# A change to a kernel

A Trainium2 kernel in raw Bass. Each change is traced through the code before it is run; then its result is given, and at the end why.

## The inputs

From the reference program:

~~~python
kernel_name = 'mk_decoder_preln_d1_seqx_r8_d394b6'
~~~

The reference program's inputs, by name, type and shape:

~~~text
x: float32 [4, 512, 128]
ctx_1024: float32 [4, 154, 128]
L0_attn_gamma: float32 []
L0_xattn_Wq: float32 [128, 128]
L0_xattn_bq: float32 [128]
L0_xattn_Wk: float32 [128, 128]
L0_xattn_bk: float32 [128]
L0_xattn_Wv: float32 [128, 128]
L0_xattn_bv: float32 [128]
L0_xattn_Wo: float32 [128, 128]
L0_xattn_bo: float32 [128]
L0_ffn_router_w: float32 [8, 128]
L0_ffn_router_b: float32 [8]
L0_ffn_expert_w: float32 [8, 128, 128]
L0_ffn_expert_b: float32 [8, 128]
~~~

## The kernel

This version passes the check below. Parts that the changes do not touch are left out, as marked.

~~~python
import concourse.bass as bass
from concourse import mybir
from contextlib import ExitStack
B, S, D = 4, 512, 128
J = 154
H = 16
DK = D // H
E = 8
P = 128
T = S // P
JM = P
JT = J - JM
JP = JM + 32
G = 4
R = H // G
PAIRS = H // 2
HALF = P // 2
EPS = 1e-5
QSCALE = float(DK) ** -0.5
K_PART = (0, 1, 2, 0, 1, 0)
Q_PART = (0, 0, 0, 1, 1, 2)
COPY = len(K_PART)
ROWS = DK * COPY
AUG = 2 * ROWS
MAXROW = AUG + 3
COPIES = 3 * E
RW, BQ, BK, RB, BV, BO = 0, E, E + 1, E + 2, 2 * E + 2, 2 * E + 2 + D
ROWS_END = BO + D
ORDER = {
    "sync": """
        keys:0 query:0 more_keys:0 mT:0 stats1:1 query:1 divide:0.0 mT:1 stats1:2 query:2 divide:1.0 mT:2
        stats1:3 store:0 query:3 store:1 divide:2.0 mT:3 store:2 store:3
    """,
    "gpsimd": """
        rstd1:0 weights:0 rstd2:0 rstd1:1 rstd2:1 rstd1:2 rstd3:0 rstd2:2 rstd1:3 rstd3:1 rstd2:3 rstd3:2
        rstd3:3
    """,
    "scalar": """
        y1T:0 keys:0 dist:0 soft:0.0 soft:0.1 soft:0.2 probs:0.0 soft:0.3 probs:0.1 probs:0.2 probs:0.3 y2T:0
        query:0 y1T:1 dist:1 soft:1.0 soft:1.1 probs:1.0 soft:1.2 soft:1.3 probs:1.1 probs:1.2 probs:1.3 mT:0
        scores:0.0 scores:0.1 scores:0.2 scores:0.3  scores:0.4 y2T:1 scores:0.5 query:1  scores:0.6 y1T:2
        scores:0.7  values:0.1 dist:2 soft:2.0 soft:2.1 soft:2.2 scores:0.8 scores:0.9 soft:2.3
         probs:2.0 probs:2.1 values:0.3 probs:2.2 probs:2.3 aoT:0 mT:1 y3T:0 scores:1.0 scores:1.1 scores:1.2 scores:1.3
         scores:1.4 mask:0 y2T:2 scores:1.5 query:2  y1T:3 scores:1.6 dist:3 scores:1.7
         fT:0 soft:3.0 scores:1.8 scores:1.9  soft:3.1 values:1.1 values:1.3 probs:3.0
        soft:3.2 probs:3.1 soft:3.3 aoT:1 probs:3.2 probs:3.3 mT:2 y3T:1 scores:2.0 scores:2.1 scores:2.2 mask:1 y2T:3 query:3
        scores:2.3  scores:2.4 scores:2.5  scores:2.6 scores:2.7 fT:1  scores:2.8
        scores:2.9  values:2.1 values:2.3 aoT:2 y3T:2 mT:3 mask:2 scores:3.0 scores:3.1 scores:3.2 scores:3.3
        scores:3.4 scores:3.5  scores:3.6 scores:3.7  scores:3.8 scores:3.9
        fT:2 values:3.1 values:3.3 aoT:3 y3T:3 mask:3 fT:3
    """,
    "vector": """
        stats1:0 y1:0 weights:0 dist:0 rowmax:0 keys:0 weights:0.1 keys:0.1 stats1:1 gather:0 y2:0 y1:1 query:0 dist:1 rowmax:1
        maxima:0.0 maxima:0.1 maxima:0.2 maxima:0.3 maxima:0.4 maxima:0.5 maxima:0.6 maxima:0.7 maxima:0.8
        maxima:0.9 maxima:0.10 mcat:0 gather:1 y2:1 stats1:2 y1:2 query:1 dist:2 divide:0.0 rowmax:2 maxima:1.0
        maxima:1.1 maxima:1.2 maxima:1.3 maxima:1.4 maxima:1.5 maxima:1.6 maxima:1.7 maxima:1.8 divide:0.1
        maxima:1.9 maxima:1.10 mcat:1 wo:0 stats1:3 y3:0 gather:2 route:0 y2:2 select:0.0 select:0.1 y1:3
        select:0.2 select:0.3 query:2 select:0.4 select:0.5 select:0.6 select:0.7 dist:3 maxima:2.0 maxima:2.1
        maxima:2.2 rowmax:3 maxima:2.3 maxima:2.4 maxima:2.5 store:0 maxima:2.6 maxima:2.7 divide:1.0 divide:1.1
        maxima:2.8 maxima:2.9 wo:1 maxima:2.10 mcat:2 y3:1 gather:3 route:1 y2:3 select:1.0 select:1.1
        select:1.2 select:1.3 select:1.4 select:1.5 query:3 select:1.6 select:1.7 maxima:3.0 maxima:3.1
        maxima:3.2 maxima:3.3 store:1 maxima:3.4 maxima:3.5 divide:2.0 divide:2.1 maxima:3.6 maxima:3.7 wo:2
        maxima:3.8 maxima:3.9 y3:2 maxima:3.10 mcat:3 route:2 select:2.0 select:2.1 select:2.2 select:2.3
# ... lines 64 to 94 left out
WARM = {
# ... lines 96 to 99 left out
def walk(engine, steps):
    for item in ORDER[engine].split():
        name, _, at = item.partition(":")
        b, _, k = at.partition(".")
        steps[name](int(b), int(k or 0))
def program(nc, x, gamma, ctxT_in, proj, rows, expert_w, expert_b, q_aug, k_aug, spread_rows, out):
    F32, BF16 = mybir.dt.float32, mybir.dt.bfloat16
    ALU, ACT, AX = mybir.AluOpType, mybir.ActivationFunctionType, mybir.AxisListType
    with ExitStack() as stack:
        def sb(name, shape, dtype=F32):
            return stack.enter_context(nc.sbuf_tensor(name, shape, dtype))
        def sem(name):
            return stack.enter_context(nc.semaphore(name))
        bank = [stack.enter_context(nc.psum_tensor(f"bank{i}", [P, S], F32)) for i in range(8)]
        ST = bank[0:2]
        MX = bank[2:4]
        YV = bank[4]
        YM = bank[5]
        A0 = bank[6]
        A1 = bank[7]
        ident = sb("ident", [P, P])
        ident16 = sb("ident16", [P, P], BF16)
        ones16 = sb("ones16", [P, P], BF16)
        idle = sb("idle", [P, S], BF16)
        zero = sb("zero", [P, 1])
        warm = sb("warm", [P, 1])
        minus_half = sb("minus_half", [P, T])
        earlier = sb("earlier", [P, E, E])
# ... lines 128 to 130 left out
        sgn = sb("sgn", [P, 1])
        nsgn = sb("nsgn", [P, 1])
        wT = sb("wT", [P, 4, P])
        cols = sb("cols", [P, ROWS_END])
        rwT = cols[:, RW:RW + E]
# ... lines 136 to 140 left out
        ewT = sb("ewT", [P, E, P])
# ... lines 142 to 145 left out
        ebias = sb("ebias", [P, P], BF16)
# ... lines 147 to 160 left out
        y1 = sb("y1", [P, T, D])
        y1T = sb("y1T", [P, S])
# ... lines 163 to 166 left out
        snsq = sb("snsq", [P, T])
        sqp = sb("sqp", [P, T, P], BF16)
        sqT = sb("sqT", [P, S], BF16)
        rm = sb("rm", [P, T])
        rma = sb("rma", [P, T])
        nrb = sb("nrb", [P, T])
# ... lines 173 to 181 left out
        y2 = sb("y2", [P, T, D])
        y2T = sb("y2T", [P, S])
# ... lines 184 to 192 left out
        PT_RING = 2 * G
        pt = sb("pt", [P, PT_RING, S])
        ptail = sb("ptail", [P, G, S])
        pvs = sb("pvs", [P, 2, S])
        rd2 = sb("rd2", [P, T, PAIRS])
        ao = sb("ao", [P, T, P])
        aoT = sb("aoT", [P, S])
        x2 = sb("x2", [P, 2, T, D])
# ... lines 201 to 204 left out
        y3 = sb("y3", [P, T, D])
        y3T = sb("y3T", [P, S])
        lg = sb("lg", [P, T, E])
# ... lines 208 to 210 left out
        maskp = sb("maskp", [P, T, P], BF16)
        maskT16 = sb("maskT16", [P, S], BF16)
        spread = sb("spread", [P, E, P], BF16)
        ym = sb("ym", [P, E, S])
        fT = sb("fT", [P, S])
        ob = sb("ob", [P, 2, T, D])
        k_scratch = nc.dram_tensor("k_scratch", [B, P, COPY, JP], BF16, kind="Internal").ap()
        q_scratch = nc.dram_tensor("q_scratch", [P, COPY, S], BF16, kind="Internal").ap()
        m_scratch = nc.dram_tensor("m_scratch", [3 * 2, PAIRS * S], BF16, kind="Internal").ap()
# ... lines 220 to 234 left out
        dist_ps, rm_ready, w_relu, rowmax = sem("dist_ps"), sem("rm_ready"), sem("w_relu"), sem("rowmax")
        p_ready, pT_ps, pT_sb, self_ps = sem("p_ready"), sem("pT_ps"), sem("pT_sb"), sem("self_ps")
        x1_ready, x1b_ready = sem("x1_ready"), sem("x1b_ready")
        y2T_ps, y2T_sb, q_ps, qf_ready = sem("y2T_ps"), sem("y2T_sb"), sem("q_ps"), sem("qf_ready")
# ... lines 239 to 242 left out
        nd_ps, ao_ready, ao_ps, aoT_sb, wo_ps, x2_ready = (
            sem("nd_ps"), sem("ao_ready"), sem("ao_ps"), sem("aoT_sb"), sem("wo_ps"), sem("x2_ready"))
        y3T_ps, y3T_sb, lg_ps, mask_ready, mask_ps, mask_sb = (
            sem("y3T_ps"), sem("y3T_sb"), sem("lg_ps"), sem("mask_ready"), sem("mask_ps"), sem("mask_sb"))
        f_ps, fT_sb, fT_ps, out_ready = sem("f_ps"), sem("fT_sb"), sem("fT_ps"), sem("out_ready")
        act_own, dve_own, pool_own = sem("act_own"), sem("dve_own"), sem("pool_own")
        def own(engine, semaphore):
            n = [0]
            def done(ins):
                n[0] += 1
                ins.then_inc(semaphore, 1)
            def settle():
                engine.wait_ge(semaphore, n[0])
            return done, settle
        def tile(t):
            return slice(t * P, (t + 1) * P)
        def col16(tensor):
            return tensor[:, :].bitcast(BF16)
        GROUP = S // J
        GROUPS = -(-T * H // GROUP)
        MAX_GROUPS = [range(g, min(g + 2, GROUPS)) for g in range(0, GROUPS, 2)]
        ITEMS = R * G + G
        def maxima_fill(b, g):
            return b * GROUPS + E * max(0, b - 1) + g
        def spread_fill(b, e):
            return min(b + 2, B) * GROUPS + E * b + e
        PARTS = [(i, i + 1) for i in range(0, ITEMS, 2)]
        RUNS = ((0, 3), (3, 2), (5, 1))
        ONE = 16
        W_LOADS = 2
        block = stack.enter_context(nc.Block())
        @block.sync
        def _(sp):
            def load(dst, src, s):
                sp.dma_start(dst, src).then_inc(s, ONE)
# ... lines 278 to 292 left out
            def write_keys(b):
                for r, n in RUNS:
                    load(k_scratch[b][:, r:r + n, :], kpart[:, 0:n, b, :], k_out)
            def stack_keys(stacks, b, s_in):
                for s in range(2):
                    load(stacks[s * ROWS:(s + 1) * ROWS, s, :, :],
                         k_scratch[b].rearrange("(a s c) k j -> s (c k) a j", s=2, c=DK)[s], s_in)
            def stats1(b, _):
                if b >= 1:
                    sp.wait_ge(k_out, 3 * B * ONE)
                    sp.wait_ge(mx_free, maxima_fill(b - 1, GROUPS))
                    stack_keys(kA, b, kA_in)
            def keys(b, _):
                sp.wait_ge(k_ready, 1)
                write_keys(0)
                sp.wait_ge(k_out, 3 * ONE)
                sp.wait_ge(kaug_in, 2 * ONE)
                stack_keys(kA, 0, kA_in)
                stack_keys(kB, 0, kB_in)
            def more_keys(b, _):
                for b in range(1, B):
                    write_keys(b)
            def query(b, _):
                for part, (got, (r, n)) in enumerate(zip((q_hi, q_mid, q_lo), RUNS)):
                    sp.wait_ge(got, b + 1)
                    load(q_scratch[:, r:r + n, :], qpart[:, part, :].unsqueeze(1).broadcast_to([P, n, S]), q_out)
                if b == 0:
                    sp.wait_ge(qaug_in, 2 * ONE)
                if b >= 2:
                    sp.wait_ge(st_ps, (b - 1) * ITEMS)
                sp.wait_ge(q_out, 3 * ONE * (b + 1))
                for s in range(2):
                    load(qs[s * ROWS:(s + 1) * ROWS, b % 2, :, :],
                         q_scratch.rearrange("(a s c) k n -> s (c k) a n", s=2, c=DK)[s], qs_in)
            def divide(b, f):
                if f == 0 and b + 1 < B:
                    sp.wait_ge(st_ps, (b + 1) * ITEMS)
                    stack_keys(kB, b + 1, kB_in)
            def mT_(b, _):
                sp.wait_ge(mT_sb, b + 1)
                load(m_scratch.rearrange("r (a n) -> (r a) n", n=S), mT[:, :], m_out)
                sp.wait_ge(m_out, ONE * (b + 1))
                load(qs[MAXROW:MAXROW + 6, b % 2, :, :].rearrange("p a n -> p (a n)"), m_scratch, m_in)
            def store(b, _):
                sp.wait_ge(out_ready, b + 1)
                load(out[b].rearrange("(t p) d -> p t d", p=P), ob[:, b % 2], stored[b % 2])
# ... lines 339 to 343 left out
        def _(pool):
# ... lines 345 to 355 left out
            g.memset(zero[:, :], 0.0).then_inc(consts, 1)
            pool.wait_ge(consts, 5)
            pool.wait_ge(gamma_in, ONE)
            done(g.tensor_scalar(gam2[:, :], gam[:, :], 2.0, 1.0, ALU.mult, ALU.mult))
            done(g.tensor_scalar(gneg[:, :], gam[:, :], -float(D), 1.0, ALU.mult, ALU.mult))
            done(g.tensor_scalar(rd1[:, 0:1], gam[:, :], 0.0, None, ALU.is_lt))
            settle()
            g.tensor_scalar(sgn[:, :], rd1[:, 0:1], 2.0, -1.0, ALU.mult, ALU.add).then_inc(gamma_ready, 1)
            g.tensor_scalar(nsgn[:, :], rd1[:, 0:1], -2.0, 1.0, ALU.mult, ALU.add).then_inc(gamma_ready, 1)
            pool.wait_ge(gamma_ready, 2)
            def norm(i, b, mv, ve, rs):
                pool.wait_ge(stats[i], b + 1)
                done(g.tensor_scalar(ve[:, :], mv[:, :, 1], EPS, 1.0, ALU.add, ALU.mult))
                settle()
                g.tensor_tensor(rs[:, :], ve[:, :], minus_half[:, :], ALU.pow).then_inc(rstd[i], 1)
            def rstd1(b, _):
                norm(0, b, mv1, ve1, rs1)
                pool.wait_ge(rstd[0], b + 1)
                if b >= 1:
                    pool.wait_ge(rowmax, b)
                    pool.wait_ge(w_relu, T * b)
                    pool.wait_ge(sqT_ps, b)
                done(g.tensor_tensor(nsr[:, :], rs1[:, :], rs1[:, :], ALU.mult))
                settle()
                done(g.tensor_tensor(nst[:, :], nsr[:, :], mv1[:, :, 1], ALU.mult))
                settle()
                done(g.tensor_scalar(nsq[:, :], nst[:, :], gneg[:, :], 1.0, ALU.mult, ALU.mult))
                settle()
                done(g.tensor_scalar(snsq[:, :], nsq[:, :], sgn[:, :], 1.0, ALU.mult, ALU.mult))
# ... lines 385 to 392 left out
                g.tensor_copy(sqp[:, :, 2], nst[:, :]).then_inc(sq_ready, 1)
            def weights(b, _):
                pool.wait_ge(weights_in, W_LOADS * ONE)
                pool.wait_ge(expert_in, 3 * ONE)
                g.tensor_scalar(bqs[:, :], bqc[:, :], QSCALE, 1.0, ALU.mult, ALU.mult).then_inc(bqs_ready, 1)
                done(g.memset(earlier[:, :, :], 1.0))
                done(g.memset(maskp[:, :, :], 0.0))
# ... lines 400 to 417 left out
                settle()
                g.tensor_tensor(ebias[0:COPIES, :], ebsum[:, 0, :], ebpart[:, 2, :], ALU.add).then_inc(bias_ready, 1)
            def rstd2(b, _):
                norm(1, b, mv2, ve2, rs2)
                if b == 0:
                    pool.wait_ge(weights_in, W_LOADS * ONE)
                if b >= 2:
                    pool.wait_ge(x2_ready, b - 1)
                pool.wait_ge(x1_ready, b + 1)
                g.tensor_tensor(x1b[:, b % 2], x1[:, :, :], bob[:, :].unsqueeze(1).broadcast_to([P, T, D]),
                                ALU.add).then_inc(x1b_ready, 1)
            def rstd3(b, _):
                norm(2, b, mv3, ve3, rs3)
            walk("gpsimd", {"rstd1": rstd1, "weights": weights, "rstd2": rstd2, "rstd3": rstd3})
        @block.scalar
        def _(act):
# ... lines 434 to 436 left out
            def y1T_(b, _):
                if b == 0:
                    act.wait_ge(gamma_ready, 2)
                act.wait_ge(y1T_ps, b + 1)
                copy(y1T[:, :], A0[:, :]).then_inc(y1T_sb, 1)
                nc.scalar.activation(y1Tg[:, :], A0[:, :], ACT.Copy, scale=gam2[:, :]).then_inc(y1T_sb, 1)
                act.wait_ge(sqT_ps, b + 1)
                copy(sqT[:, :], col16(A1)[:, 0:S]).then_inc(y1T_sb, 1)
            def dist(b, _):
                for t in range(T):
                    act.wait_ge(rm_ready, T * b + t + 1)
                    if b >= 1:
                        act.wait_ge(pT_ps, T * (b - 1) + t + 1)
                    nc.scalar.activation(w[:, t, :], (A0, A1)[t % 2][:, :], ACT.Relu, bias=snsq[:, t:t + 1],
                                         scale=sgn[:, :]).then_inc(w_relu, 1)
            def soft(b, t):
                act.wait_ge(rowmax, b + 1)
                act.wait_ge(w_relu, T * b + t + 1)
                if b >= 1:
                    act.wait_ge(x1_ready, b)
                nc.scalar.activation(w[:, t, :], w[:, t, :], ACT.Exp, bias=nrb[:, t:t + 1], scale=sgn[:, :],
                                     accum_out=den[:, t:t + 1]).then_inc(p_ready, 1)
            def probs(b, t):
                act.wait_ge(pT_ps, T * b + t + 1)
                if b >= 1:
                    act.wait_ge(self_ps, b)
                copy(pT[:, t, :, :], (A0, A1)[t % 2][:, :].rearrange("p (u i) -> p u i", u=T)).then_inc(pT_sb, 1)
            def keys(b, _):
                act.wait_ge(setup_ps, 1)
                act.wait_ge(weights_in, W_LOADS * ONE)
                for i in range(2):
                    nc.scalar.activation(kf[:, 2 * i:2 * i + 2, :],
                                         (ST[1], MX[0])[i][:, 0:2 * J].rearrange("p (b j) -> p b j", b=2),
                                         ACT.Identity, bias=bkc[:, :]).then_inc(setup_sb, 1)
            def y2T_(b, _):
                act.wait_ge(y2T_ps, b + 1)
                copy(y2T[:, :], A1[:, :]).then_inc(y2T_sb, 1)
            def query(b, _):
                act.wait_ge(q_ps, b + 1)
                if b == 0:
                    act.wait_ge(bqs_ready, 1)
                if b >= 1:
                    act.wait_ge(q_out, 3 * ONE * b)
                    act.wait_ge(q_lo, b)
                nc.scalar.activation(qf[:, :], A0[:, :], ACT.Identity, bias=bqs[:, :],
                                     scale=QSCALE).then_inc(qf_ready, 1)
                act.wait_ge(qf_ready, b + 1)
                copy(qpart[:, 0, :], qf[:, :]).then_inc(q_hi, 1)
            def mT_(b, _):
                act.wait_ge(mT_ps, b + 1)
                if b >= 1:
                    act.wait_ge(m_out, ONE * b)
                copy(mT[:, :], col16(MX[0])[0:3 * H, 0:S]).then_inc(mT_sb, 1)
            def scores(b, part):
                for i in PARTS[part]:
# ... lines 492 to 503 left out
            def values(b, k):
                if k % 2:
                    act.wait_ge(pv_ps, b * R + k + 1)
                    if b >= 1:
                        act.wait_ge(nd_ps, 2 * b)
                    copy(pvs[:, k // 2, :], YV[:, :]).then_inc(pvs_sb, 1)
            def aoT_(b, _):
                act.wait_ge(ao_ps, b + 1)
                copy(aoT[:, :], YM[:, :]).then_inc(aoT_sb, 1)
            def y3T_(b, _):
                act.wait_ge(y3T_ps, b + 1)
                if b >= 1:
                    act.wait_ge(mx_free, spread_fill(b - 1, E))
                copy(y3T[:, :], YM[:, :]).then_inc(y3T_sb, 1)
            def mask(b, _):
                act.wait_ge(mask_ps, b + 1)
                if b >= 1:
                    act.wait_ge(f_ps, b)
                copy(maskT16[:, :], col16(YM)[:, 0:S]).then_inc(mask_sb, 1)
            def fT_(b, _):
                act.wait_ge(f_ps, b + 1)
                copy(fT[:, :], YM[:, :]).then_inc(fT_sb, 1)
            walk("scalar", {"y1T": y1T_, "dist": dist, "soft": soft, "probs": probs, "keys": keys,
                  "y2T": y2T_, "query": query, "mT": mT_, "scores": scores, "values": values, "aoT": aoT_,
                  "y3T": y3T_, "mask": mask, "fT": fT_})
        @block.vector
        def _(dve):
            done, settle = own(dve, dve_own)
            v = nc.vector
            v.memset(idle[:, :], 1.0).then_inc(idle_set, 1)
            def stats_of(i, src, st, mv):
                for t in range(T):
                    done(v.bn_stats(st[:, t, :], src(t)))
                settle()
                for t in range(T):
                    last = v.bn_aggr(mv[:, t, :], st[:, t, :])
                last.then_inc(stats[i], 1)
            def normalise(i, b, src, mv, rs, y):
                dve.wait_ge(stats[i], b + 1)
                dve.wait_ge(rstd[i], b + 1)
                for t in range(T):
                    last = v.tensor_scalar(y[:, t, :], src(t), mv[:, t, 0:1], rs[:, t:t + 1], ALU.subtract, ALU.mult)
                last.then_inc(normed[i], 1)
            def stats1(b, _):
                dve.wait_ge(x_in[b], ONE)
                if b >= 1:
                    dve.wait_ge(sq_ready, b)
                stats_of(0, lambda t: xs[:, b, t, :], st1, mv1)
            def y1_(b, _):
                if b >= 1:
                    dve.wait_ge(self_ps, b)
                normalise(0, b, lambda t: xs[:, b, t, :], mv1, rs1, y1)
            def dist(b, _):
                for t in range(T):
                    dve.wait_ge(dist_ps, T * b + t + 1)
                    v.tensor_reduce(rm[:, t:t + 1], (A0, A1)[t % 2][:, :], AX.X, ALU.max).then_inc(rm_ready, 1)
            def rowmax_(b, _):
                dve.wait_ge(rm_ready, T * (b + 1))
                dve.wait_ge(sq_ready, b + 1)
                if b == 0:
                    dve.wait_ge(gamma_ready, 2)
                if b >= 1:
                    dve.wait_ge(p_ready, T * b)
                done(v.scalar_tensor_tensor(out=rma[:, :], in0=rm[:, :], scalar=sgn[:, :], in1=snsq[:, :],
                                            op0=ALU.mult, op1=ALU.add))
                settle()
                v.tensor_scalar(nrb[:, :], rma[:, :], 0.0, nsgn[:, :], ALU.max, ALU.mult).then_inc(rowmax, 1)
            def gather(b, _):
                dve.wait_ge(p_ready, T * (b + 1))
                done(v.reciprocal(rd1[:, :], den[:, :]))
                settle()
                dve.wait_ge(self_ps, b + 1)
                if b >= 1:
                    dve.wait_ge(x1b_ready, b)
                for t in range(T):
                    last = v.scalar_tensor_tensor(out=x1[:, t, :], in0=A0[:, tile(t)], scalar=rd1[:, t:t + 1],
                                                  in1=xs[:, b, t, :], op0=ALU.mult, op1=ALU.add)
                last.then_inc(x1_ready, 1)
                dve.wait_ge(x1_ready, b + 1)
                stats_of(1, lambda t: x1[:, t, :], st2, mv2)
            def y2_(b, _):
                normalise(1, b, lambda t: x1[:, t, :], mv2, rs2, y2)
            def weights(b, k):
                if k == 0:
                    done(v.memset(kpart[:, :, :, :], 0.0))
                    return
                done(v.memset(vm[:, :, :, :], 0.0))
                done(v.memset(vt[:, :, :, :, :], 0.0))
                settle()
                for s in range(2):
                    done(v.memset(vm[:, :, s::2, 16 * s + DK:16 * s + 2 * DK], 1.0))
                for k in range(R):
                    c = 16 * (k % 2) + DK
                    done(v.memset(vt[32 * k:32 * k + JT, :, :, k // 2, c:c + DK], 1.0))
            def keys(b, k):
                dve.wait_ge(setup_sb, 2)
                dve.wait_ge(weights_in, W_LOADS * ONE)
                if k == 0:
                    key_parts()
                else:
                    values_in()
            def key_parts():
                settle()
                done(v.tensor_copy(kpart[:, 0, :, 0:J], kf[:, :, :]))
                settle()
                done(v.tensor_tensor(kr[:, :, :], kf[:, :, :], kpart[:, 0, :, 0:J], ALU.subtract))
                settle()
                done(v.tensor_copy(kpart[:, 1, :, 0:J], kr[:, :, :]))
                settle()
                v.tensor_tensor(kpart[:, 2, :, 0:J], kr[:, :, :], kpart[:, 1, :, 0:J], ALU.subtract).then_inc(k_ready, 1)
            def values_in():
# ... lines 615 to 621 left out
                for k in range(R):
                    rows, c = slice(32 * k, 32 * k + JT), 16 * (k % 2)
                    bias = bvb[rows, :].rearrange("p (g k d) -> p k g d", g=G, d=DK)[:, k]
                    v.tensor_tensor(vt[rows, :, :, k // 2, c:c + DK],
                                    YV[rows, 0:32 * B].rearrange("p (b g d) -> p b g d", b=B, d=DK),
                                    bias.unsqueeze(1).broadcast_to([JT, B, G, DK]), ALU.add).then_inc(v_ready, 1)
            def query(b, _):
                dve.wait_ge(q_hi, b + 1)
                v.tensor_tensor(qr[:, :], qf[:, :], qpart[:, 0, :], ALU.subtract).then_inc(q_rest, 1)
                dve.wait_ge(q_rest, b + 1)
                v.tensor_copy(qpart[:, 1, :], qr[:, :]).then_inc(q_mid, 1)
                dve.wait_ge(q_mid, b + 1)
                v.tensor_tensor(qpart[:, 2, :], qr[:, :], qpart[:, 1, :], ALU.subtract).then_inc(q_lo, 1)
            def maxima(b, k):
                negated = nm[:, :, :].rearrange("p t h -> p (t h)")
                for g in MAX_GROUPS[k]:
                    n, heads = maxima_fill(b, g), min(GROUP, T * H - GROUP * g)
                    dve.wait_ge(mx_full, n + 1)
                    v.tensor_reduce(negated[:, GROUP * g:GROUP * g + heads],
                                    MX[n % 2][:, 0:heads * J].rearrange("p (s j) -> p s j", s=heads),
                                    AX.X, ALU.max, negate=True).then_inc(mx_free, 1)
            def mcat_(b, _):
                neg = nm[:, :, :].rearrange("p t (a s) -> p t s a", s=2)
                rest = nmr[:, :, :].rearrange("p t (s a) -> p t s a", s=2)
                part = [mcat[:, :, i, :].rearrange("p t (s a) -> p t s a", s=2) for i in range(3)]
                dve.wait_ge(mx_free, maxima_fill(b, GROUPS))
                done(v.tensor_copy(part[0], neg))
                settle()
                done(v.tensor_tensor(rest, neg, part[0], ALU.subtract))
                settle()
                done(v.tensor_copy(part[1], rest))
                settle()
                v.tensor_tensor(part[2], rest, part[1], ALU.subtract).then_inc(mcat_ready, 1)
            def divide(b, f):
                nd = YM[:, :].rearrange("p (t c x) -> p t c x", t=T, x=2 * DK)
                dve.wait_ge(nd_ps, 2 * b + f + 1)
                done(v.reciprocal(rd2[:, :, :], nd[:, :, :, DK]))
                settle()
                v.tensor_tensor(ao[:, :, f * HALF:(f + 1) * HALF].rearrange("p t (c d) -> p t c d", d=DK),
                                nd[:, :, :, 0:DK], rd2[:, :, :].unsqueeze(3).broadcast_to([P, T, PAIRS, DK]),
                                ALU.mult).then_inc(ao_ready, 1)
            def wo(b, _):
                dve.wait_ge(wo_ps, b + 1)
                dve.wait_ge(x1b_ready, b + 1)
                v.tensor_tensor(x2[:, b % 2], YV[:, :].rearrange("p (t d) -> p t d", t=T), x1b[:, b % 2],
                                ALU.add).then_inc(x2_ready, 1)
                dve.wait_ge(x2_ready, b + 1)
                stats_of(2, lambda t: x2[:, b % 2, t, :], st3, mv3)
            def y3_(b, _):
                normalise(2, b, lambda t: x2[:, b % 2, t, :], mv3, rs3, y3)
            def route(b, _):
                dve.wait_ge(lg_ps, b + 1)
                if b == 0:
                    dve.wait_ge(consts, 6)
                    dve.wait_ge(weights_in, W_LOADS * ONE)
                done(v.tensor_tensor(lg[:, :, :], YM[:, 0:T * E].rearrange("p (t e) -> p t e", t=T),
                                     rbb[:, :].unsqueeze(1).broadcast_to([P, T, E]), ALU.add))
                settle()
                other = lg[:, :, :].unsqueeze(2).broadcast_to([P, T, E, E])
                mine = lg[:, :, :].unsqueeze(3).broadcast_to([P, T, E, E])
                done(v.tensor_tensor(cmp_eq[:, :, :, :], other, mine, ALU.is_equal))
                done(v.tensor_tensor(cmp_gt[:, :, :, :], other, mine, ALU.is_gt))
                settle()
                done(v.tensor_tensor(cmp_eq[:, :, :, :], cmp_eq[:, :, :, :],
                                     earlier[:, :, :].unsqueeze(1).broadcast_to([P, T, E, E]), ALU.mult))
                settle()
                done(v.tensor_tensor(cmp_gt[:, :, :, :], cmp_gt[:, :, :, :], cmp_eq[:, :, :, :], ALU.add))
                settle()
                done(v.tensor_reduce(rank[:, :, :], cmp_gt[:, :, :, :], AX.X, ALU.add))
                settle()
                v.tensor_scalar(maskp[:, :, 0:COPIES].rearrange("p t (i e) -> p t i e", e=E),
                                rank[:, :, :].unsqueeze(2).broadcast_to([P, T, 3, E]), 1.5, None,
                                ALU.is_lt).then_inc(mask_ready, 1)
            def select(b, e):
                if e == 0:
                    dve.wait_ge(y3T_sb, b + 1)
                    if b >= 1:
                        dve.wait_ge(f_ps, b)
                n = spread_fill(b, e)
                dve.wait_ge(mx_full, n + 1)
                v.tensor_tensor(ym[:, e, :], MX[n % 2][:, :], y3T[:, :], ALU.mult).then_inc(mx_free, 1)
            def store(b, _):
                dve.wait_ge(fT_ps, b + 1)
                if b >= 2:
                    dve.wait_ge(stored[b % 2], ONE * (b // 2))
                v.tensor_tensor(ob[:, b % 2], YM[:, :].rearrange("p (t d) -> p t d", t=T), x2[:, b % 2],
                                ALU.add).then_inc(out_ready, 1)
            walk("vector", {"stats1": stats1, "y1": y1_, "dist": dist, "rowmax": rowmax_,
                  "gather": gather, "y2": y2_, "weights": weights, "keys": keys, "query": query, "maxima": maxima,
                  "mcat": mcat_, "divide": divide, "wo": wo, "y3": y3_, "route": route, "select": select, "store": store})
        @block.tensor
        def _(pe):
            mm = nc.tensor.matmul
            pe.wait_ge(idle_set, 1)
            def warm(bank_, step):
                for _ in range(WARM.get(step, 0)):
                    mm(bank_[:, :], idle[:, 0:P], idle[:, :], start=True, stop=True)
            def turn(bank_, src, id_=ident):
                for t in range(T):
                    last = nc.tensor.transpose(bank_[:, tile(t)], src(t), id_[:, :])
                return last
            def keys(b, _):
                pe.wait_ge(weights_in, W_LOADS * ONE)
                pe.wait_ge(ctx_in, ONE)
                for i in range(2):
                    mm((ST[1], MX[0])[i][:, 0:2 * J], wT[:, 1, :], ctxT[:, 2 * i:2 * i + 2, 0:J], start=True, stop=True)
                for i in range(B):
                    mm(YM[:, tile(i)], ctxT[:, i, 0:JM], wT[:, 2, :], start=True, stop=True)
                for i in range(B):
                    for k in range(R):
                        last = mm(YV[32 * k:32 * k + 32, 32 * i:32 * i + 32], ctxT[:, i, JM:JP],
                                  wT[:, 2, :].rearrange("p (g k d) -> p k g d", g=G, d=DK)[:, k],
                                  start=True, stop=True)
                last.then_inc(setup_ps, 1)
            def y1T_(b, _):
                if b >= 1:
                    pe.wait_ge(y2T_sb, b)
                    pe.wait_ge(qf_ready, b)
                warm(A0, f"y1T:{b}")
                if b == 0:
                    pe.wait_ge(consts, 5)
                pe.wait_ge(normed[0], b + 1)
                turn(A0, lambda t: y1[:, t, :]).then_inc(y1T_ps, 1)
                pe.wait_ge(sq_ready, b + 1)
                turn(col16(A1), lambda t: sqp[:, t, :], ident16).then_inc(sqT_ps, 1)
            def dist(b, _):
                pe.wait_ge(y1T_sb, 3 * (b + 1))
                for t in range(T):
                    if t >= 2:
                        pe.wait_ge(w_relu, T * b + t - 1)
                    mm((A0, A1)[t % 2][:, :], y1T[:, tile(t)], y1Tg[:, :], start=True, stop=False)
                    mm((A0, A1)[t % 2][:, :], ones16[:, :], sqT[:, :], start=False, stop=True).then_inc(dist_ps, 1)
            def probs(b, t):
                if t < 2:
                    pe.wait_ge(w_relu, T * b + t + 3)
                else:
                    pe.wait_ge(pT_sb, T * b + t - 1)
                if t == 0:
                    warm(A0, f"probs:{b}")
                pe.wait_ge(p_ready, T * b + t + 1)
                turn((A0, A1)[t % 2], lambda u: w[:, t, tile(u)]).then_inc(pT_ps, 1)
            def self_(b, _):
                pe.wait_ge(pT_sb, T * b + 3)
                for t in range(T):
                    if t == T - 1:
                        pe.wait_ge(pT_sb, T * (b + 1))
                    for u in range(T):
                        last = mm(A0[:, tile(t)], pT[:, t, u, :], y1[:, u, :], start=(u == 0), stop=(u == T - 1))
                last.then_inc(self_ps, 1)
            def y2T_(b, _):
                pe.wait_ge(pT_sb, T * (b + 1))
                warm(A1, f"y2T:{b}")
                pe.wait_ge(normed[1], b + 1)
                turn(A1, lambda t: y2[:, t, :]).then_inc(y2T_ps, 1)
            def query(b, _):
                pe.wait_ge(x1_ready, b + 1)
                warm(A0, f"query:{b}")
                pe.wait_ge(y2T_sb, b + 1)
                mm(A0[:, :], wT[:, 0, :], y2T[:, :], start=True, stop=True).then_inc(q_ps, 1)
            def pieces(g):
                found, n = [], GROUP * g
                while n < min(GROUP * (g + 1), T * H):
                    heads = 2 if n % 2 == 0 and n + 2 <= min(GROUP * (g + 1), T * H) else 1
                    found.append((n // H, n % H // 2, n % 2, heads))
                    n += heads
                return found
            def maxima(b, k):
# ... lines 789 to 797 left out
                for g in MAX_GROUPS[k]:
# ... lines 799 to 802 left out
                    for t, a, s, heads in pieces(g):
                        last = mm(MX[n % 2][:, at * J:(at + heads) * J], qs[:, b % 2, a, tile(t)],
                                  kA[:, s:s + heads, a, 0:J], start=True, stop=True)
                        at += heads
                    last.then_inc(mx_full, 1)
            def mT_(b, _):
                pe.wait_ge(mcat_ready, b + 1)
                turn(col16(MX[0])[0:3 * H], lambda t: mcat[:, t, :, :].rearrange("p i h -> p (i h)"),
                     ident16).then_inc(mT_ps, 1)
            def scores(b, part):
                if part == 0:
# ... lines 814 to 818 left out
                for i in PARTS[part]:
# ... lines 820 to 827 left out
                    else:
                        h = R * (i % G) + i // G - 1
                        last = mm(ST[n % 2][:, :], kB[:, h % 2, h // 2, 0:JM],
                                  qs[:, b % 2, h // 2, :], start=True, stop=True)
                    last.then_inc(st_ps, 1)
            def values(b, k):
                if k == 0 and b == 0:
# ... lines 835 to 839 left out
                if k % 2 == 0:
                    warm(YV, f"values:{b}.{k}")
                    pe.wait_ge(exps, b * ITEMS + G)
                    for g in range(G):
                        mm(YV[32 * g:32 * g + 32, :], vt[:, b, g, k // 2, :], ptail[:, g, :],
                           start=True, stop=False, skip_group_check=True)
                pe.wait_ge(exps, b * ITEMS + G * (k + 2))
                for g in range(G):
                    last = mm(YV[32 * g:32 * g + 32, :], vm[:, b, R * g + k, :], pt[:, (G * k + g) % PT_RING, :],
                              start=False, stop=(k % 2 == 1), skip_group_check=True)
                last.then_inc(pv_ps, 1)
            def divide(b, f):
                if f == 0 and b >= 1:
                    pe.wait_ge(out_ready, b)
                if f == 1:
                    pe.wait_ge(ao_ready, 2 * b + 1)
                warm(YM, f"divide:{b}.{f}")
                pe.wait_ge(pvs_sb, 2 * b + f + 1)
                turn(YM, lambda t: pvs[:, f, tile(t)]).then_inc(nd_ps, 1)
            def aoT_(b, _):
                pe.wait_ge(ao_ready, 2 * b + 2)
                turn(YM, lambda t: ao[:, t, :]).then_inc(ao_ps, 1)
            def wo(b, _):
                warm(YV, f"wo:{b}")
                pe.wait_ge(aoT_sb, b + 1)
                for t in range(T):
                    last = mm(YV[:, tile(t)], aoT[:, tile(t)], wT[:, 3, :], start=True, stop=True)
                last.then_inc(wo_ps, 1)
            def y3T_(b, _):
                warm(YM, f"y3T:{b}")
                pe.wait_ge(normed[2], b + 1)
                turn(YM, lambda t: y3[:, t, :]).then_inc(y3T_ps, 1)
            def route(b, _):
                pe.wait_ge(y3T_sb, b + 1)
                for t in range(T):
                    last = mm(YM[:, t * E:(t + 1) * E], y3T[:, tile(t)], rwT[:, :], start=True, stop=True)
                last.then_inc(lg_ps, 1)
            def mask(b, _):
                if b == B - 1:
                    pe.wait_ge(mT_sb, B)
                    pe.wait_ge(mx_free, spread_fill(b, 0))
                    warm(MX[0], f"mask:{b}")
                pe.wait_ge(mask_ready, b + 1)
                turn(col16(YM), lambda t: maskp[:, t, :], ident16).then_inc(mask_ps, 1)
            def spread_(b, e):
                n = spread_fill(b, e)
                if e == 0:
                    pe.wait_ge(mT_sb, min(b + 2, B))
                    pe.wait_ge(mx_free, n)
                    warm(MX[n % 2], f"spread:{b}")
                    pe.wait_ge(mask_sb, b + 1)
                    if b == 0:
                        pe.wait_ge(expert_in, 3 * ONE)
                pe.wait_ge(mx_free, n - 1)
                mm(MX[n % 2][:, :], spread[:, e, :], maskT16[:, :], start=True, stop=True).then_inc(mx_full, 1)
            def experts(b, e):
                if e == 0:
                    pe.wait_ge(mask_sb, b + 1)
                    if b == 0:
                        pe.wait_ge(bias_ready, 1)
                        pe.wait_ge(expert_in, 3 * ONE)
                    mm(YM[:, :], ebias[:, :], maskT16[:, :], start=True, stop=False)
                pe.wait_ge(mx_free, spread_fill(b, e) + 1)
                last = mm(YM[:, :], ewT[:, e, :], ym[:, e, :], start=False, stop=(e == E - 1))
                if e == E - 1:
                    last.then_inc(f_ps, 1)
            def fT_(b, _):
                pe.wait_ge(fT_sb, b + 1)
                turn(YM, lambda t: fT[:, tile(t)]).then_inc(fT_ps, 1)
            walk("tensor", {"y1T": y1T_, "dist": dist, "probs": probs, "self": self_,
                  "keys": keys, "y2T": y2T_, "query": query, "maxima": maxima, "mT": mT_, "scores": scores,
                  "values": values, "divide": divide, "aoT": aoT_, "wo": wo, "y3T": y3T_, "route": route,
                  "mask": mask, "spread": spread_, "experts": experts, "fT": fT_})
_OUTS = [((B, S, D), 'float32')]
def alibi_rows():
# ... lines 915 to 927 left out
def laid_out(inputs):
# ... lines 929 to 939 left out
    expert_b = np.concatenate([np.tile(get("ffn_expert_b"), (3, 1)), np.repeat(np.eye(3, dtype=np.float32), E, axis=0)],
# ... lines 941 to 945 left out
def kernel(**inputs):
# ... lines 947 to 952 left out
    def take(name, a):
        arrays[f"in_{name}_dram"] = a
        args.append(nc.dram_tensor(f"in_{name}_dram", a.shape, _mybir.dt.from_np(a.dtype), kind="ExternalInput").ap())
    for name, a in laid_out(inputs).items():
        take(name, _np.ascontiguousarray(a))
    for i, (shape, dtype) in enumerate(_OUTS):
        dt = _mybir.dt.from_np(_np.dtype(dtype))
        args.append(nc.dram_tensor(f"out_{i}_dram", shape, dt, kind="ExternalOutput").ap())
# ... lines 961 to 965 left out
~~~

## The check

Each version is built for the chip and then run in the instruction-level simulator with its race detector on. The run must end, and the outputs must be finite and agree with the reference within bounds. A version can fail by a data race, a semaphore race, a deadlock, NaN or inf, wrong values, a read of memory that it has not written, or a refusal by the build. The simulator fills memory that was never written with NaN and refuses most reads of bytes that still belong to an earlier tile.

## Change 1, to the kernel above

~~~diff
--- before.py
+++ after.py
@@ -36,7 +36,7 @@
         rstd3:3
     """,
     "scalar": """
-        y1T:0 keys:0 dist:0 soft:0.0 soft:0.1 soft:0.2 probs:0.0 soft:0.3 probs:0.1 probs:0.2 probs:0.3 y2T:0
+        y1T:0 keys:0 dist:0.0 dist:0.1 dist:0.2 dist:0.3 soft:0.0 soft:0.1 soft:0.2 probs:0.0 soft:0.3 probs:0.1 probs:0.2 probs:0.3 y2T:0
         query:0 y1T:1 dist:1 soft:1.0 soft:1.1 probs:1.0 soft:1.2 soft:1.3 probs:1.1 probs:1.2 probs:1.3 mT:0
         scores:0.0 scores:0.1 scores:0.2 scores:0.3  scores:0.4 y2T:1 scores:0.5 query:1  scores:0.6 y1T:2
         scores:0.7  values:0.1 dist:2 soft:2.0 soft:2.1 soft:2.2 scores:0.8 scores:0.9 soft:2.3
@@ -50,7 +50,7 @@
         fT:2 values:3.1 values:3.3 aoT:3 y3T:3 mask:3 fT:3
     """,
     "vector": """
-        stats1:0 y1:0 weights:0 dist:0 rowmax:0 keys:0 weights:0.1 keys:0.1 stats1:1 gather:0 y2:0 y1:1 query:0 dist:1 rowmax:1
+        stats1:0 y1:0 weights:0 dist:0.0 rowmax:0.0 dist:0.1 rowmax:0.1 dist:0.2 rowmax:0.2 dist:0.3 rowmax:0.3  keys:0 weights:0.1 keys:0.1 stats1:1 gather:0 y2:0 y1:1 query:0 dist:1 rowmax:1
         maxima:0.0 maxima:0.1 maxima:0.2 maxima:0.3 maxima:0.4 maxima:0.5 maxima:0.6 maxima:0.7 maxima:0.8
         maxima:0.9 maxima:0.10 mcat:0 gather:1 y2:1 stats1:2 y1:2 query:1 dist:2 divide:0.0 rowmax:2 maxima:1.0
         maxima:1.1 maxima:1.2 maxima:1.3 maxima:1.4 maxima:1.5 maxima:1.6 maxima:1.7 maxima:1.8 divide:0.1
@@ -117,6 +117,7 @@
         YM = bank[5]
         A0 = bank[6]
         A1 = bank[7]
+        YMS = [YM] * (B - 1) + [A0]
         ident = sb("ident", [P, P])
         ident16 = sb("ident16", [P, P], BF16)
         ones16 = sb("ones16", [P, P], BF16)
@@ -266,6 +267,8 @@
             return b * GROUPS + E * max(0, b - 1) + g
         def spread_fill(b, e):
             return min(b + 2, B) * GROUPS + E * b + e
+        def rowmax_count(b, t):
+            return t + 1 if b == 0 else T + b
         PARTS = [(i, i + 1) for i in range(0, ITEMS, 2)]
         RUNS = ((0, 3), (3, 2), (5, 1))
         ONE = 16
@@ -372,7 +375,7 @@
                 norm(0, b, mv1, ve1, rs1)
                 pool.wait_ge(rstd[0], b + 1)
                 if b >= 1:
-                    pool.wait_ge(rowmax, b)
+                    pool.wait_ge(rowmax, rowmax_count(b - 1, T - 1))
                     pool.wait_ge(w_relu, T * b)
                     pool.wait_ge(sqT_ps, b)
                 done(g.tensor_tensor(nsr[:, :], rs1[:, :], rs1[:, :], ALU.mult))
@@ -442,15 +445,15 @@
                 nc.scalar.activation(y1Tg[:, :], A0[:, :], ACT.Copy, scale=gam2[:, :]).then_inc(y1T_sb, 1)
                 act.wait_ge(sqT_ps, b + 1)
                 copy(sqT[:, :], col16(A1)[:, 0:S]).then_inc(y1T_sb, 1)
-            def dist(b, _):
-                for t in range(T):
+            def dist(b, k):
+                for t in (range(k, k + 1) if b == 0 else range(T)):
                     act.wait_ge(rm_ready, T * b + t + 1)
                     if b >= 1:
                         act.wait_ge(pT_ps, T * (b - 1) + t + 1)
                     nc.scalar.activation(w[:, t, :], (A0, A1)[t % 2][:, :], ACT.Relu, bias=snsq[:, t:t + 1],
                                          scale=sgn[:, :]).then_inc(w_relu, 1)
             def soft(b, t):
-                act.wait_ge(rowmax, b + 1)
+                act.wait_ge(rowmax, rowmax_count(b, t))
                 act.wait_ge(w_relu, T * b + t + 1)
                 if b >= 1:
                     act.wait_ge(x1_ready, b)
@@ -459,7 +462,7 @@
             def probs(b, t):
                 act.wait_ge(pT_ps, T * b + t + 1)
                 if b >= 1:
-                    act.wait_ge(self_ps, b)
+                    act.wait_ge(self_ps, T * b)
                 copy(pT[:, t, :, :], (A0, A1)[t % 2][:, :].rearrange("p (u i) -> p u i", u=T)).then_inc(pT_sb, 1)
             def keys(b, _):
                 act.wait_ge(setup_ps, 1)
@@ -509,20 +512,22 @@
                     copy(pvs[:, k // 2, :], YV[:, :]).then_inc(pvs_sb, 1)
             def aoT_(b, _):
                 act.wait_ge(ao_ps, b + 1)
-                copy(aoT[:, :], YM[:, :]).then_inc(aoT_sb, 1)
+                copy(aoT[:, :], YMS[b][:, :]).then_inc(aoT_sb, 1)
             def y3T_(b, _):
                 act.wait_ge(y3T_ps, b + 1)
                 if b >= 1:
                     act.wait_ge(mx_free, spread_fill(b - 1, E))
-                copy(y3T[:, :], YM[:, :]).then_inc(y3T_sb, 1)
+                copy(y3T[:, :], YMS[b][:, :]).then_inc(y3T_sb, 1)
             def mask(b, _):
                 act.wait_ge(mask_ps, b + 1)
                 if b >= 1:
                     act.wait_ge(f_ps, b)
-                copy(maskT16[:, :], col16(YM)[:, 0:S]).then_inc(mask_sb, 1)
+                copy(maskT16[:, :], col16(YMS[b])[:, 0:S]).then_inc(mask_sb, 1)
             def fT_(b, _):
                 act.wait_ge(f_ps, b + 1)
-                copy(fT[:, :], YM[:, :]).then_inc(fT_sb, 1)
+                if b >= 1:
+                    act.wait_ge(fT_ps, b)
+                copy(fT[:, :], YMS[b][:, :]).then_inc(fT_sb, 1)
             walk("scalar", {"y1T": y1T_, "dist": dist, "soft": soft, "probs": probs, "keys": keys,
                   "y2T": y2T_, "query": query, "mT": mT_, "scores": scores, "values": values, "aoT": aoT_,
                   "y3T": y3T_, "mask": mask, "fT": fT_})
@@ -551,31 +556,32 @@
                 stats_of(0, lambda t: xs[:, b, t, :], st1, mv1)
             def y1_(b, _):
                 if b >= 1:
-                    dve.wait_ge(self_ps, b)
+                    dve.wait_ge(self_ps, T * b)
                 normalise(0, b, lambda t: xs[:, b, t, :], mv1, rs1, y1)
-            def dist(b, _):
-                for t in range(T):
+            def dist(b, k):
+                for t in (range(k, k + 1) if b == 0 else range(T)):
                     dve.wait_ge(dist_ps, T * b + t + 1)
                     v.tensor_reduce(rm[:, t:t + 1], (A0, A1)[t % 2][:, :], AX.X, ALU.max).then_inc(rm_ready, 1)
-            def rowmax_(b, _):
-                dve.wait_ge(rm_ready, T * (b + 1))
+            def rowmax_(b, t):
+                cols = slice(t, t + 1) if b == 0 else slice(0, T)
+                dve.wait_ge(rm_ready, T * b + cols.stop)
                 dve.wait_ge(sq_ready, b + 1)
                 if b == 0:
                     dve.wait_ge(gamma_ready, 2)
                 if b >= 1:
                     dve.wait_ge(p_ready, T * b)
-                done(v.scalar_tensor_tensor(out=rma[:, :], in0=rm[:, :], scalar=sgn[:, :], in1=snsq[:, :],
+                done(v.scalar_tensor_tensor(out=rma[:, cols], in0=rm[:, cols], scalar=sgn[:, :], in1=snsq[:, cols],
                                             op0=ALU.mult, op1=ALU.add))
                 settle()
-                v.tensor_scalar(nrb[:, :], rma[:, :], 0.0, nsgn[:, :], ALU.max, ALU.mult).then_inc(rowmax, 1)
+                v.tensor_scalar(nrb[:, cols], rma[:, cols], 0.0, nsgn[:, :], ALU.max, ALU.mult).then_inc(rowmax, 1)
             def gather(b, _):
                 dve.wait_ge(p_ready, T * (b + 1))
                 done(v.reciprocal(rd1[:, :], den[:, :]))
                 settle()
-                dve.wait_ge(self_ps, b + 1)
                 if b >= 1:
                     dve.wait_ge(x1b_ready, b)
                 for t in range(T):
+                    dve.wait_ge(self_ps, T * b + t + 1)
                     last = v.scalar_tensor_tensor(out=x1[:, t, :], in0=A0[:, tile(t)], scalar=rd1[:, t:t + 1],
                                                   in1=xs[:, b, t, :], op0=ALU.mult, op1=ALU.add)
                 last.then_inc(x1_ready, 1)
@@ -653,7 +659,7 @@
                 settle()
                 v.tensor_tensor(part[2], rest, part[1], ALU.subtract).then_inc(mcat_ready, 1)
             def divide(b, f):
-                nd = YM[:, :].rearrange("p (t c x) -> p t c x", t=T, x=2 * DK)
+                nd = YMS[b][:, :].rearrange("p (t c x) -> p t c x", t=T, x=2 * DK)
                 dve.wait_ge(nd_ps, 2 * b + f + 1)
                 done(v.reciprocal(rd2[:, :, :], nd[:, :, :, DK]))
                 settle()
@@ -671,10 +677,12 @@
                 normalise(2, b, lambda t: x2[:, b % 2, t, :], mv3, rs3, y3)
             def route(b, _):
                 dve.wait_ge(lg_ps, b + 1)
+                if b >= 1:
+                    dve.wait_ge(mask_ps, b)
                 if b == 0:
                     dve.wait_ge(consts, 6)
                     dve.wait_ge(weights_in, W_LOADS * ONE)
-                done(v.tensor_tensor(lg[:, :, :], YM[:, 0:T * E].rearrange("p (t e) -> p t e", t=T),
+                done(v.tensor_tensor(lg[:, :, :], YMS[b][:, 0:T * E].rearrange("p (t e) -> p t e", t=T),
                                      rbb[:, :].unsqueeze(1).broadcast_to([P, T, E]), ALU.add))
                 settle()
                 other = lg[:, :, :].unsqueeze(2).broadcast_to([P, T, E, E])
@@ -704,7 +712,7 @@
                 dve.wait_ge(fT_ps, b + 1)
                 if b >= 2:
                     dve.wait_ge(stored[b % 2], ONE * (b // 2))
-                v.tensor_tensor(ob[:, b % 2], YM[:, :].rearrange("p (t d) -> p t d", t=T), x2[:, b % 2],
+                v.tensor_tensor(ob[:, b % 2], YMS[b][:, :].rearrange("p (t d) -> p t d", t=T), x2[:, b % 2],
                                 ALU.add).then_inc(out_ready, 1)
             walk("vector", {"stats1": stats1, "y1": y1_, "dist": dist, "rowmax": rowmax_,
                   "gather": gather, "y2": y2_, "weights": weights, "keys": keys, "query": query, "maxima": maxima,
@@ -767,7 +775,7 @@
                         pe.wait_ge(pT_sb, T * (b + 1))
                     for u in range(T):
                         last = mm(A0[:, tile(t)], pT[:, t, u, :], y1[:, u, :], start=(u == 0), stop=(u == T - 1))
-                last.then_inc(self_ps, 1)
+                    last.then_inc(self_ps, 1)
             def y2T_(b, _):
                 pe.wait_ge(pT_sb, T * (b + 1))
                 warm(A1, f"y2T:{b}")
@@ -849,16 +857,18 @@
                               start=False, stop=(k % 2 == 1), skip_group_check=True)
                 last.then_inc(pv_ps, 1)
             def divide(b, f):
-                if f == 0 and b >= 1:
+                if f == 0 and 1 <= b < B - 1:
                     pe.wait_ge(out_ready, b)
+                if f == 0 and b == B - 1:
+                    pe.wait_ge(qf_ready, B)
                 if f == 1:
                     pe.wait_ge(ao_ready, 2 * b + 1)
-                warm(YM, f"divide:{b}.{f}")
+                warm(YMS[b], f"divide:{b}.{f}")
                 pe.wait_ge(pvs_sb, 2 * b + f + 1)
-                turn(YM, lambda t: pvs[:, f, tile(t)]).then_inc(nd_ps, 1)
+                turn(YMS[b], lambda t: pvs[:, f, tile(t)]).then_inc(nd_ps, 1)
             def aoT_(b, _):
                 pe.wait_ge(ao_ready, 2 * b + 2)
-                turn(YM, lambda t: ao[:, t, :]).then_inc(ao_ps, 1)
+                turn(YMS[b], lambda t: ao[:, t, :]).then_inc(ao_ps, 1)
             def wo(b, _):
                 warm(YV, f"wo:{b}")
                 pe.wait_ge(aoT_sb, b + 1)
@@ -866,13 +876,13 @@
                     last = mm(YV[:, tile(t)], aoT[:, tile(t)], wT[:, 3, :], start=True, stop=True)
                 last.then_inc(wo_ps, 1)
             def y3T_(b, _):
-                warm(YM, f"y3T:{b}")
+                warm(YMS[b], f"y3T:{b}")
                 pe.wait_ge(normed[2], b + 1)
-                turn(YM, lambda t: y3[:, t, :]).then_inc(y3T_ps, 1)
+                turn(YMS[b], lambda t: y3[:, t, :]).then_inc(y3T_ps, 1)
             def route(b, _):
                 pe.wait_ge(y3T_sb, b + 1)
                 for t in range(T):
-                    last = mm(YM[:, t * E:(t + 1) * E], y3T[:, tile(t)], rwT[:, :], start=True, stop=True)
+                    last = mm(YMS[b][:, t * E:(t + 1) * E], y3T[:, tile(t)], rwT[:, :], start=True, stop=True)
                 last.then_inc(lg_ps, 1)
             def mask(b, _):
                 if b == B - 1:
@@ -880,7 +890,7 @@
                     pe.wait_ge(mx_free, spread_fill(b, 0))
                     warm(MX[0], f"mask:{b}")
                 pe.wait_ge(mask_ready, b + 1)
-                turn(col16(YM), lambda t: maskp[:, t, :], ident16).then_inc(mask_ps, 1)
+                turn(col16(YMS[b]), lambda t: maskp[:, t, :], ident16).then_inc(mask_ps, 1)
             def spread_(b, e):
                 n = spread_fill(b, e)
                 if e == 0:
@@ -898,14 +908,14 @@
                     if b == 0:
                         pe.wait_ge(bias_ready, 1)
                         pe.wait_ge(expert_in, 3 * ONE)
-                    mm(YM[:, :], ebias[:, :], maskT16[:, :], start=True, stop=False)
+                    mm(YMS[b][:, :], ebias[:, :], maskT16[:, :], start=True, stop=False)
                 pe.wait_ge(mx_free, spread_fill(b, e) + 1)
-                last = mm(YM[:, :], ewT[:, e, :], ym[:, e, :], start=False, stop=(e == E - 1))
+                last = mm(YMS[b][:, :], ewT[:, e, :], ym[:, e, :], start=False, stop=(e == E - 1))
                 if e == E - 1:
                     last.then_inc(f_ps, 1)
             def fT_(b, _):
                 pe.wait_ge(fT_sb, b + 1)
-                turn(YM, lambda t: fT[:, tile(t)]).then_inc(fT_ps, 1)
+                turn(YMS[b], lambda t: fT[:, tile(t)]).then_inc(fT_ps, 1)
             walk("tensor", {"y1T": y1T_, "dist": dist, "probs": probs, "self": self_,
                   "keys": keys, "y2T": y2T_, "query": query, "maxima": maxima, "mT": mT_, "scores": scores,
                   "values": values, "divide": divide, "aoT": aoT_, "wo": wo, "y3T": y3T_, "route": route,
~~~

### Trace

1. The hunks, in order.
 - ORDER splits `dist:0` on scalar into four steps. On vector it interleaves `dist:0.k` with `rowmax:0.k`.
 - `YMS` picks bank 5 for b=0..2 and A0 (bank 6) for b=3. `rowmax_count` is new.
 - Pool `rstd1` and scalar `soft` use the new rowmax count. `dist` takes k on scalar and vector.
 - `probs` and `y1_` wait for `self_ps` at T*b. `rowmax_` works on columns. `gather` waits per tile.
 - `aoT_`, `y3T_`, `mask`, `fT_`, vector `divide`, `route`, `store` and the tensor steps take `YMS[b]`.
 - `fT_` gains a `fT_ps` wait and `route` gains a `mask_ps` wait.
 - `self_` increments `self_ps` after every tile.
 - Tensor `divide` drops `out_ready` at b=3 and waits for `qf_ready` at B.

2. ORDER and batch 0. The walk gives k=0..3, and `range(k, k + 1)` handles one tile each. Vector reduces tile 0 (rm_ready 1), then `rowmax:0.0` writes rma and nrb column 0 (rowmax 1). Scalar relu 0 waits for rm_ready 1. Tensor dist t=2 waits for `w_relu` 1, which does not depend on rowmax, so no cycle forms. Column slices keep shape [P,1], and the fp32 SBUF operands remain legal. `cols` is local to `rowmax_`, so the outer weight tensor is not rebound for anyone else.

3. Counts of `rowmax`. Batch 0 gives 1,2,3,4, batch 1 gives 5, batch 2 gives 6 and batch 3 gives 7. `rowmax_count(1, t)` is 4+1=5 and `rowmax_count(3, t)` is 7. Pool before batch 1 waits for `rowmax_count(0, 3)`=4, and before batch 2 for 5. All match. For b=1 `rowmax:1` has k=0, yet `cols` is 0:4 and the wait is 4+4=8, as needed.

4. Counts of `self_ps`. Tensor is its only incrementer: 4 per batch, 16 in all. `probs(1)` and `y1(1)` wait for 4, and b=3 waits for 12, the end of `self(2)`. The last tile of `gather(0)` waits for 4 and that of `gather(3)` for 16. Every old user is converted in the printed lines.

5. Does `gather` still have the bank to itself? Formerly it waited for `self_ps` at b+1, raised only after all sixteen matmuls of the batch. Now, for t=0, vector waits for `self_ps` at T*b+1 and reads `A0[:, tile(0)]`. Tensor, having raised that count, proceeds to `mm(A0[:, tile(1)], ...)`. All four tiles are columns of one [P, 512] fp32 tensor, which is bank 6: tile 0 is bytes 0 to 511 and tile 1 is bytes 512 to 1023 of the same 2 KiB. The bytes are disjoint, but all quadrants are shared.

6. Is there an order from another wait? Before the loop vector has `p_ready` at 4(b+1), and `x1b_ready` at b when b>=1. `p_ready` orders none of the batch's `self` matmuls. Tensor tiles 0, 1 and 2 need `pT_sb` at T*b+3, and tile 3 needs T*(b+1). Neither waits for vector's read. `x1_ready` comes after all four reads, and tensor waits for it only in `query`. Thus vector's read of tile 0 has no order against the writes of tiles 1, 2 and 3. The read of tile 1 has none against tiles 2 and 3, and that of tile 2 has none against tile 3. Only the read of tile 3 follows everything.

7. Can these overlap in time? Tile 3 is held until scalar has made the fourth pT copy, while vector may already have p_ready 4(b+1) and self_ps T*b+3. So vector can be reading tile 0, 1 or 2 as tensor writes tile 3. At b=0 vector has `keys:0.1` and `stats1:1` in front, so the overlap may be missed in one timing, but it is unordered in the semaphore graph. The Trainium skill on PSUM says that a TensorE write and a VectorE read in one bank and quadrant at once raise `PSUM_COLLISION`, even on disjoint columns, and that guarding must be by bank, not address. The printed code elsewhere obeys this: scalar `dist` waits for `rm_ready` although it does not read `rm`, which separates the two readers of A0. The new gather breaks that pattern.

8. `start=True` on tile(1) clears written bits across the whole bank. The group of tile 0 has stopped and its data stays, so values are not harmed; only access order is at issue.

9. A0 reuse at b=3. Tensor `divide(3,0)` waits for `qf_ready` 4, which follows scalar's read of A0 in `query(3)`. That depended on q_ps 4, which followed x1_ready 4 and the gather. The `warm` call follows the wait. No later y1T, dist or query exists on the printed scalar list, so A0 is free.

10. Dropping `out_ready` at b=3. Store 2 reads YM while batch 3 writes A0, which is separate. Shared SBUF: fT is guarded by `fT_ps` 3, maskp by `mask_ps` 3, maskT16 by `f_ps` 3, ym by `f_ps` 3, and y3T by `mx_free`. `x2[:, 1]` is rewritten by `wo(3)` after `store(1)`: tensor `divide(2,0)` waits for `out_ready` 2, and vector waits for its `nd_ps` 5 in `divide(2,0)` before `wo(3)`. The tensor ORDER is in omitted lines, so its placement of `fT:2` is not judged.

11. Deadlock through `fT_`: `fT(2)` on scalar waits for `fT_ps` 2, produced by tensor from `fT_sb` 2, an earlier scalar step. For `route(3)`, `mask_ps` 3 precedes f_ps 3. Nothing printed forms a cycle.

12. Weighing: counts, the A0 takeover and the new guards close. What remains is the vector read of A0 in `gather` against the tensor writes of the next tiles in the same bank, on every batch. A checker that orders by bank should report it first; one that compares only bytes or exact overlap in time could let the version through. The forecast is a bank conflict counted as a data race.

Verdict before the run: it fails with a data race (chance of passing: 32 in 100).

### Result

The version failed with a data race.

~~~text
PsumBankConflict: PSUM bank conflict (core 0): DVE READ(bank6) and the earlier PE WRITE(bank6) both use PSUM bank 6, partitions 0-31, and nothing orders them: the earlier instruction is PE instruction #96 and engine DVE is only synchronized with PE instructions through #84.
Prior Instruction I-1754 :  PE Matmult out=[dt.float32@bank6_set+384:[[512, 128], [1, 128]]] in=[dt.float32@y1_set+384:[[512, 128], [1, 128]], dt.float32@pT_set+1920:[[2048, 128], [1, 128]]] start_tensor_calc=False stop_tensor_calc=True tile_size=(128, 128) tile_position=(0, 0)  update:S[self_ps]++1
Current Instruction I-968 : DVE TensorScalarPtr wait:S[self_ps]>=1 out=[dt.float32@x1_set:[[512, 128], [1, 128]]] in=[dt.float32@bank6_set:[[512, 128], [1, 128]], dt.float32@rd1_set:[[4, 128], [1, 1]], dt.float32@xs_set:[[2048, 128], [1, 128]]] op0=AluOpType.mult reverse0=False op1=AluOpType.add reverse1=False apply_transpose=False is_tensor_scalar_addr=False is_scalar_tensor_tensor=True is_tensor_tensor_scan=False negate_second_output=False 
~~~

## Trying a fix

Steps 5 to 7 found this. DVE I-968 reads tile 0 of `bank6_set` after `self_ps` 1, synchronized through PE #84; PE #96, twelve matmuls later, writes tile 3 at +384. The read must follow the batch's last increment, `self_ps` T * (b + 1).

~~~diff
--- before.py
+++ after.py
@@ -581,6 +581,6 @@
                 if b >= 1:
                     dve.wait_ge(x1b_ready, b)
+                dve.wait_ge(self_ps, T * (b + 1))
                 for t in range(T):
-                    dve.wait_ge(self_ps, T * b + t + 1)
                     last = v.scalar_tensor_tensor(out=x1[:, t, :], in0=A0[:, tile(t)], scalar=rd1[:, t:t + 1],
                                                   in1=xs[:, b, t, :], op0=ALU.mult, op1=ALU.add)
~~~

Waiting for counts 4, 8, 12 and 16 puts all four A0 reads after the sixteen matmuls of their batch, as before the change. Tensor finishes `self` without needing this read, so no new cycle forms. The per-tile increments, split rowmax and `YMS` stay. The remaining risk is a second fault in the move of batch 3 to A0, where the tensor order is left out; the printed waits cover that bank. Chance of passing: 88 in 100.

The patched version passed the check.

The run confirms that waiting for all sixteen matmuls before the first A0 read clears the conflict, and no second fault shows; the patched version was not run on a chip. It is a real cure. It gives up the overlap of `gather` with later tiles, so the per-tile increments of `self_ps` no longer release any read early. One increment per batch, with counts in `b`, would serve too. No run tested the `YMS` hunks alone.

## Why change 1 failed

The rule that decides the case is that engines are kept apart by PSUM bank and quadrant, not by byte. It comes from the message, and the Trainium skill's PSUM page agrees. Before the change the single increment after the whole of `self_`, with `dve.wait_ge(self_ps, b + 1)` ahead of the loop, protected these reads.

That page measured TensorE writes against VectorE reads, at disjoint columns too, raising `PSUM_COLLISION`, with mostly wrong data read. On a chip the run can end with that error and with wrong values whenever timing lets the two accesses meet.

The trace in hindsight. Steps 5 to 7 decided it, and they hold: the tiles share a bank, and no wait orders vector's early reads against the later writes. The result settles step 12's doubt: disjoint bytes did not save the version. The conflict was reported in batch 0, for want of an order; the report does not show that the two accesses overlapped in time there, which step 7 left open. The patched version keeps the A0 takeover, the dropped `out_ready` wait at b=3 and the new `fT_ps` wait, and it passed, so the simulator found no fault in what steps 9 to 11 closed. Step 10 left the tensor ORDER unjudged because its lines are left out.

To carry over. When one completion semaphore for a PSUM result is split into per-tile increments, check whether the tiles share a bank and quadrant: a reader on another engine that is released after the first tile conflicts with the TensorE writes of the later tiles, even at disjoint columns, unless another wait orders them.
